# A change to a kernel

A Trainium2 kernel in raw Bass. Each change is traced through the code before it is run; then its result is given, and at the end why.

## The inputs

The reference program's inputs, by name, type and shape:

~~~text
x: float32 [6250, 256]
src: int32 [106250]
dst: int32 [106250]
edge_type_8: int32 [106250]
edge_weight1: float32 [106250, 1]
L0_gnn_weight: float32 [4, 256, 256]
L0_gnn_w_comp: float32 [8, 4]
L0_gnn_loop_weight: float32 [256, 256]
L0_gnn_h_bias: float32 [256]
L0_ffn_gate_w: float32 [256, 16]
L0_ffn_gate_b: float32 [16]
L0_ffn_w1: float32 [16, 256, 512]
L0_ffn_b1: float32 [16, 512]
L0_ffn_w2: float32 [16, 512, 256]
L0_ffn_b2: float32 [16, 256]
L0_ffn_gamma: float32 [256]
L0_ffn_beta: float32 [256]
~~~

## The kernel

This version passes the check below. Parts that the changes do not touch are left out, as marked.

~~~python
from contextlib import ExitStack
import concourse.bass as bass
from concourse import mybir
F32 = mybir.dt.float32
I32 = mybir.dt.int32
U32 = mybir.dt.uint32
ALU = mybir.AluOpType
ACT = mybir.ActivationFunctionType
AX = mybir.AxisListType
N_NODES = 6250
N_EDGES = 106250
D = 256
RELS = 8
BASES = 4
EXPERTS = 16
FF = 512
EPS = 1e-5
P = 128
TILE = 125
TILES = N_NODES // TILE
assert TILE * TILES == N_NODES
EDGE_COLS = 832
EDGES_PAD = P * EDGE_COLS
LAST_COLS = N_EDGES - (P - 1) * EDGE_COLS
BLOCK = 32
BLOCKS = EDGE_COLS // BLOCK
CHUNKS = 2
ROUND = CHUNKS * P
# ... lines 29 to 34 stand in the diff
MAX_ROUNDS = EDGES_PAD // ROUND + MIN_ROUNDS
WAVES = 2
WAVE_TILES = [23, 27]
WAVE_START = [0, 23]
assert sum(WAVE_TILES) == TILES
CAP = (-(-max(WAVE_TILES) * TILE // P) + 1) * P
REGIONS = EXPERTS * CAP
# ... lines 42 to 44 left out
MOE = [RING * (TILES - MIX_FROM),
       -(-((2 * WAVE_TILES[1] * TILE + EXPERTS * (P - 1)) // P) // RING) * RING]
assert MOE[0] >= (2 * WAVE_TILES[0] * TILE + EXPERTS * (P - 1)) // P
MOE_ALL = sum(MOE)
# ... lines 49 to 56 stand in the diff
def build(nc, x, src, dst, etype, eweight, basis, comp, loop_w, h_bias, gate_w, gate_b, w_cat,
          gamma, beta, out):
    ctx = ExitStack()
    with ctx:
        def sb(name, shape, dt=F32):
            return ctx.enter_context(nc.sbuf_tensor(name, shape, dt))
        def sem(name):
            return ctx.enter_context(nc.semaphore(name))
# ... lines 65 to 69 left out
        pair_d = dram("pair_d", (N_NODES, 2 * D))
        disp_d = [dram(f"disp{w}_d", (REGIONS + P + 1, D)) for w in range(WAVES)]
        moe_d = [dram(f"moe{w}_d", (MOE[w] * P, D)) for w in range(WAVES)]
        ident = sb("ident", [P, P])
        ones = sb("ones", [P, P])
        row0 = sb("row0", [P, P])
        before = sb("before", [P, P])
        zeros = sb("zeros", [P, D])
# ... lines 78 to 85 left out
        gam = sb("gam", [P, D])
        bet = sb("bet", [P, D])
        src_i = sb("src_i", [P, EDGE_COLS], I32)
        dst_i = sb("dst_i", [P, EDGE_COLS], I32)
        et_i = sb("et_i", [P, EDGE_COLS], I32)
        nrm = sb("nrm", [P, EDGE_COLS])
        meta = sb("meta", [P, EDGE_COLS, 3], I32)
        tail_meta = sb("tail_meta", [P, (META_ROWS - EDGES_PAD) // P, 3], I32)
        meta_f = meta[:, :, :].bitcast(F32)
        bmin = sb("bmin", [P, BLOCKS])
        bmax = sb("bmax", [P, BLOCKS])
        bid = sb("bid", [P, BLOCKS])
        bidr = sb("bidr", [P, BLOCKS])
        tlo = sb("tlo", [P, TILES])
        candA = sb("candA", [P, TILES, BLOCKS])
        candB = sb("candB", [P, TILES, BLOCKS])
        ends = sb("ends", [P, 2 * TILES])
        ends1 = sb("ends1", [2 * TILES, 1])
# ... lines 104 to 110 left out
        comp_s = sb("comp_s", [P, RELS * BASES])
        bas = sb("bas", [P, BASES, 2, D])
        w_rel = sb("w_rel", [P, 2, RELS, D])
        xin = [sb(f"xin{i}", [TILE, D]) for i in range(2)]
# ... lines 115 to 120 left out
        hr = [sb(f"hr{i}", [TILE, RELS * D]) for i in range(2)]
# ... lines 122 to 154 left out
        padr_i = [sb(f"padr_i{w}", [TILE, EXPERTS], I32) for w in range(WAVES)]
# ... lines 156 to 166 left out
        xd = [sb(f"xd{i}", [P, D]) for i in range(RING)]
        xdT = [sb(f"xdT{i}", [P, 2, P]) for i in range(RING)]
        w_s = [sb(f"w_s{i}", [P, W_COLS]) for i in range(RING)]
        hT = [sb(f"hT{i}", [P, 4, P]) for i in range(RING)]
# ... lines 171 to 187 stand in the diff
        h_p = bank[5:8]
        const_loaded = sem("const_loaded")
        edges_loaded = sem("edges_loaded")
        basis_loaded = sem("basis_loaded")
        pool_const = sem("pool_const")
        pads_set = sem("pads_set")
        zeros_set = sem("zeros_set")
        meta_built = sem("meta_built")
        nrm_copied = sem("nrm_copied")
        meta_stored = sem("meta_stored")
        zero_rows = sem("zero_rows")
        ends_ready = sem("ends_ready")
        ends_turned = sem("ends_turned")
        ends_max = sem("ends_max")
        ends_back = sem("ends_back")
        ranges_ready = sem("ranges_ready")
        w_ready = sem("w_ready")
        x_loaded = [sem(f"x_loaded{i}") for i in range(2)]
        var_ready = sem("var_ready")
        std_ready = sem("std_ready")
        xn_ready = sem("xn_ready")
# ... lines 209 to 217 left out
        gathered = [[sem(f"gathered{q}_{c}") for c in range(CHUNKS)] for q in range(PHASES)]
# ... lines 219 to 235 left out
        rank_done = sem("rank_done")
# ... lines 237 to 242 stand in the diff
        w_loaded = [sem(f"w_loaded{i}") for i in range(RING)]
# ... lines 244 to 250 left out
        moe_stored = [sem(f"moe_stored{w}") for w in range(WAVES)]
# ... lines 252 to 265 stand in the diff
            u1 = eng.snap((r >> (PHASES.bit_length() - 1)) + 1, min_val=1, max_val=TILES * MAX_ROUNDS)
            q = eng.snap(r & (PHASES - 1), min_val=0, max_val=PHASES - 1)
# ... lines 268 to 290 left out
        def all_tiles(eng, one, peel=False):
# ... lines 292 to 303 left out
            with eng.Fori(MIX_FROM + 1 + peel, TILES) as t:
# ... lines 305 to 316 stand in the diff
                             ).then_inc(edges_loaded, 16)
                sp.dma_start(dst_t[P - 1:P, 0:LAST_COLS],
                             src_t[(P - 1) * EDGE_COLS:N_EDGES].rearrange("(p c) -> p c", p=1)
                             ).then_inc(edges_loaded, 16)
# ... lines 321 to 325 left out
            sp.dma_start(gam[:, :], gamma.rearrange("(a o) -> a o", a=1).to_broadcast([P, D])).then_inc(const_loaded, 16)
            sp.dma_start(bet[:, :], beta.rearrange("(a o) -> a o", a=1).to_broadcast([P, D])).then_inc(const_loaded, 16)
            def load_x(t, i):
                sp.dma_start(xin[i][:, :], x[bass.ds(t * TILE, TILE), :]).then_inc(x_loaded[i], 16)
            def store_h(t, i):
                sp.wait_ge(xnT_ready, t + 1)
                sp.dma_start(xnT_d[bass.ds(t * P, P), :], xnT[i][:, :, :].rearrange("p k n -> p (k n)")
                             ).then_inc(xnT_stored[i], 16)
                sp.wait_ge(h_out_act, 2 * t + 2)
                sp.wait_ge(h_out_dve, 2 * t + 2)
                sp.dma_start(h_d[bass.ds(t * TILE * RELS, TILE * RELS), :].rearrange("(n r) o -> n (r o)", r=RELS),
                             hr[i][:, :]).then_inc(h_stored[i], 16)
            def store_edges():
                sp.wait_ge(meta_built, 1)
                sp.wait_ge(nrm_copied, 1)
                sp.dma_start(meta_d[0:EDGES_PAD, :].rearrange("(p c) f -> p (c f)", p=P),
                             meta[:, :, :].rearrange("p c f -> p (c f)")).then_inc(meta_stored, 16)
                sp.dma_start(meta_d[EDGES_PAD:META_ROWS, :].rearrange("(p c) f -> p (c f)", p=P),
                             tail_meta[:, :, :].rearrange("p c f -> p (c f)")).then_inc(meta_stored, 16)
# ... lines 345 to 361 stand in the diff
            sp.wait_ge(meta_stored, 32)
# ... lines 363 to 368 left out
            def load_meta(q, u1):
                e0 = sp.snap(edge, min_val=0, max_val=META_ROWS - ROUND)
                sp.wait_ge(phase_free[q], u1)
                sp.dma_start(m_s[q][:, :], meta_d[bass.ds(e0, ROUND), :].rearrange("(p c) f -> p (c f)", p=P)
                             ).then_inc(meta_loaded[q], 16)
                sp.reg_add(edge, edge, ROUND)
# ... lines 375 to 403 stand in the diff
            nc.gpsimd.memset(row0[:, :], 0.0)
# ... lines 405 to 426 left out
            pool.drain().then_inc(pool_const, 1)
# ... lines 428 to 439 left out
            def scatter(t, w):
# ... lines 441 to 443 left out
                for k in range(2):
                    nc.gpsimd.indirect_dma_start(
                        out=disp_d[w], out_offset=bass.IndirectOffsetOnAxis(ap=slots[:, k:k + 1], axis=0),
# ... lines 447 to 453 stand in the diff
            scatter(TILES - 2, 1)
            scatter(TILES - 1, 1)
            def gather_y(t, i, w):
                pool.wait_ge(sl_ready, t + 1)
# ... lines 458 to 479 stand in the diff
                nc.scalar.activation(sd[i][:, :], mv[i][:, 1:2], ACT.Sqrt, bias=eps[0:TILE, :]).then_inc(std_ready, 1)
            def act_h(t, i, warm):
                act.wait_ge(xnT_done, t + 1)
                if warm:
                    act.wait_ge(xnT_stored[i], (t // 2) * 16)
                nc.scalar.copy(xnT[i][:, :, :].rearrange("p k n -> p (k n)"), bank[4 + i][:, 0:2 * TILE]
                               ).then_inc(xnT_ready, 1)
            def act_out(t, i, warm):
                if warm:
                    act.wait_ge(h_stored[i], (t // 2) * 16)
                for j in (0, 2):
# ... lines 491 to 513 stand in the diff
                act.dma_start(xd[k][:, :], disp_d[w][bass.ds(row, P), :]).then_inc(xd_loaded[k], 16)
            def load_weights(i, k):
                word = act.value_load(moe_t[0:1, bass.ds(i, 1)], min_val=0, max_val=REGIONS * 32 + 31)
                expert = act.snap((word >> 1) & (EXPERTS - 1), min_val=0, max_val=EXPERTS - 1)
                act.dma_start(w_s[k][:, :], w_cat[bass.ds(expert * P, P), :], cond=(word & 1) == 1
                              ).then_inc(w_loaded[k], 16)
            def act_turn(i, k):
                act.wait_ge(xdT_done, i + 1)
                nc.scalar.copy(xdT[k][:, :, :].rearrange("p k n -> p (k n)"), xdT_p[:, 0:2 * P]).then_inc(xdT_ready, 1)
            def act_relu(i, k):
                act.wait_ge(mm1_done, i + 1)
                for f in range(4):
                    last = nc.scalar.activation(hT[k][:, f, :], h_p[k][:, f * P:(f + 1) * P], ACT.Relu,
                                                bias=w_s[k][:, W_B1 + f:W_B1 + f + 1])
                last.then_inc(hT_ready, 1)
            def store_rows(i, k, w, j):
                act.wait_ge(yo_ready, i + 1)
                act.dma_start(moe_d[w][bass.ds(j * P, P), :], yo[k][:, :]).then_inc(yo_stored[k], 16)
            def finish_std(t):
                act.wait_ge(var2_ready, t + 1)
                nc.scalar.activation(sd_c[:, :], mv_c[:, 1:2], ACT.Sqrt, bias=eps[0:TILE, :]).then_inc(std2_ready, 1)
            def finish_send(t, warm):
                act.wait_ge(xn2_ready, t + 1)
                if warm:
                    for k in range(2):
                        act.wait_ge(sent[k], t * 16)
                nc.scalar.copy(send[:, :], pair[:, 1, :]).then_inc(send_ready, 1)
# ... lines 541 to 543 left out
            def finish_turn(t):
                act.wait_ge(x2T_done, t + 1)
                nc.scalar.copy(xn2T[:, :, :].rearrange("p k n -> p (k n)"), x2T_p[:, 0:2 * TILE]).then_inc(x2T_ready, 1)
            def act_tile(t, w1, w2, m, warm, last=False):
# ... lines 548 to 560 left out
                if not last:
                    act.wait_ge(agg_open, t + 1)
                    act.dma_start(xT_c[:, :], xnT_d[bass.ds(t * P + P, P), :]).then_inc(xTc_loaded, 16)
# ... lines 564 to 568 left out
                act.dma_start(x_c[:, :], x[bass.ds(t * TILE, TILE), :]).then_inc(xc_loaded, 16)
# ... lines 570 to 587 left out
            act.wait_ge(moe_table, 1)
            for k in range(2):
                act.wait_ge(sent[k], 16 * w1)
            with act.Fori(w1 + 2, MIX_FROM) as t:
                act_tile(t, 1, 1, None, True)
                for j in range(EXPERTS // GAP_TILES):
                    e = (t - (w1 + 2)) * (EXPERTS // GAP_TILES) + j
                    r = act.value_load(padr_i[0][0:1, bass.ds(e, 1)], min_val=0, max_val=REGIONS - P)
                    act.dma_start(disp_d[0][bass.ds(r, P), :], zeros[:, :]).then_inc(gaps_zeroed, 16)
            act.wait_ge(gaps_zeroed, 16 * EXPERTS)
# ... lines 598 to 601 left out
            with act.Fori(MIX_FROM + 1, TILES - 1) as t:
                act_tile(t, 1, 1, t - MIX_FROM, True)
            act_tile(TILES - 1, 1, 1, ITERS_A - 1, True, last=True)
# ... lines 605 to 619 stand in the diff
            load_weights(MOE[0], 0)
            def e_std(t, i):
# ... lines 622 to 631 stand in the diff
                    seam = isinstance(m, int) and m == 0
                    act_turn(s, k)
                    if ahead:
# ... lines 635 to 640 left out
                    if ahead or k < RING - 1:
# ... lines 642 to 649 stand in the diff
            act.nop(nofuse=True).then_inc(moe_stored[0], 1)
            with act.Fori(1, ITERS_B - 1) as m:
# ... lines 652 to 655 left out
            store_rows(MOE_ALL - 1, RING - 1, 1, MOE[1] - 1)
# ... lines 657 to 670 stand in the diff
            v.memset(src_i[96:P, :], 0).then_inc(pads_set, 1)
            v.memset(dst_i[96:P, :], NO_NODE).then_inc(pads_set, 1)
            v.memset(et_i[96:P, :], 0).then_inc(pads_set, 1)
            v.memset(nrm[96:P, :], 0.0).then_inc(pads_set, 1)
# ... lines 675 to 681 left out
                v.memset(seen[w][:, :], 0.0)
# ... lines 683 to 703 stand in the diff
                dve.drain()
                v.bn_aggr(mv[i][:, :], st[i][:, :]).then_inc(var_ready, 1)
            def dve_xn(t, i):
                dve.wait_ge(std_ready, t + 1)
                v.reciprocal(rs[i][:, :], sd[i][:, :])
                dve.drain()
                v.tensor_scalar(xn[i][:, :], xin[i][:, :], mv[i][:, 0:1], rs[i][:, :], ALU.subtract, ALU.mult
                                ).then_inc(xn_ready, 1)
            def dve_out(t, i, warm):
                if warm:
                    dve.wait_ge(h_stored[i], (t // 2) * 16)
# ... lines 715 to 744 stand in the diff
                v.tensor_scalar(has[:, :], er[:, 0:TILES], 0.5, None, ALU.is_ge)
                v.tensor_scalar(fst[:, :], er[:, 0:TILES], -1.0, BIG, ALU.mult, ALU.add)
                dve.drain()
                v.tensor_tensor(fst[:, :], fst[:, :], has[:, :], ALU.mult)
                dve.drain()
                v.tensor_scalar(start_t[:, :], fst[:, :], float(BLOCK), None, ALU.mult)
                v.tensor_tensor(rnf[:, :], er[:, TILES:2 * TILES], fst[:, :], ALU.subtract)
                dve.drain()
                v.tensor_scalar(rni[:, :], rnf[:, :], float(ROUND // BLOCK - 1), None, ALU.add)
                dve.drain()
                v.tensor_scalar(rni[:, :], rni[:, :], (ROUND // BLOCK).bit_length() - 1, None,
                                ALU.arith_shift_right)
# ... lines 757 to 781 stand in the diff
                dve.wait_ge(meta_loaded[q], u1 * 16)
                for c in range(CHUNKS):
                    last = v.tensor_scalar(hot[q][:, c, :], iota_n[:, :], m_f[q][:, 3 * c + 1:3 * c + 2],
                                           m_f[q][:, 3 * c + 2:3 * c + 3], ALU.is_equal, ALU.mult)
                last.then_inc(hot_ready[q], 1)
            def residual(t, warm):
# ... lines 788 to 796 left out
                v.bn_aggr(mv_c[:, :], st_c[:, :]).then_inc(var2_ready, 1)
            def norm2(t):
# ... lines 799 to 804 left out
                v.tensor_tensor(pair[:, 0, :], pair[:, 0, :], bet[0:TILE, :], ALU.add).then_inc(pair_ready, 1)
            def pick(t):
# ... lines 807 to 819 left out
                v.tensor_tensor(both[0:TILE, :], oh[:, 0, :], oh[:, 1, :], ALU.add).then_inc(both_ready, 1)
            def place(t, w, warm):
                dve.wait_ge(rank_done, t + 1)
                if warm:
                    for k in range(2):
                        dve.wait_ge(sent[k], t * 16)
# ... lines 826 to 836 left out
            def add_b2(i, k, warm, uses=0):
# ... lines 838 to 840 left out
                v.tensor_tensor(yo[k][:, :], y_p[:, 0:D], w_s[k][:, W_B2:W_B2 + D], ALU.add).then_inc(yo_ready, 1)
            def expert_table(w):
                n, at = MOE[w], w * MOE[0]
                dve.wait_ge(count_done, w + 1)
                v.tensor_copy(cnt[:, :], rank_p[0:TILE, 64 + 32 * w:64 + 32 * w + EXPERTS])
# ... lines 846 to 852 stand in the diff
                dve.drain()
                v.tensor_tensor_scan(cum[:, :], ones[0:TILE, 0:EXPERTS], nt_f[:, :], 0.0, ALU.mult, ALU.add)
                v.tensor_scalar(step[:, :], nt_f[:, :], -float(P), float(CAP), ALU.mult, ALU.add)
# ... lines 856 to 876 left out
                dve.drain().then_inc(moe_table, 1)
# ... lines 878 to 932 left out
            v.reciprocal(wt[:, 0, :], wden[:, :])
            dve.drain()
            v.tensor_tensor(wt[:, 1, :], wt[:, 1, :], wt[:, 0, :], ALU.mult)
# ... lines 936 to 967 stand in the diff
                    buf = (k - 2) % RING
# ... lines 969 to 980 stand in the diff
            with dve.Fori(2, ITERS_B) as m:
                b_iteration(m)
# ... lines 983 to 1013 stand in the diff
            def turn(dst_p, rows_, n):
                for k in range(2):
                    last = nc.tensor.transpose(dst_p[:, k * n:(k + 1) * n], rows_[:, k * P:(k + 1) * P],
                                               ident[0:n, 0:n])
                return last
            pe.wait_ge(pool_const, 1)
            def pe_turn(t, i):
                pe.wait_ge(xn_ready, t + 1)
                turn(bank[4 + i], xn[i], TILE).then_inc(xnT_done, 1)
# ... lines 1023 to 1028 stand in the diff
                        pe.wait_ge(h_out_dve, 2 * t - 1 + j // 2)
                    for k in range(2):
                        last = mm(bank[j][0:TILE, :], xnT[i][:, k, :],
                                  w_rel[:, k, 2 * j:2 * j + 2, :].rearrange("p r o -> p (r o)"),
# ... lines 1033 to 1055 stand in the diff
            pe.wait_ge(const_loaded, 96)
# ... lines 1057 to 1080 left out
            def count(w):
                pe.wait_ge(slots_ready, WAVE_START[w] + WAVE_TILES[w])
                mm(rank_p[0:TILE, 64 + 32 * w:64 + 32 * w + EXPERTS], ones[:, 0:TILE], seen[w][:, :],
                   start=True, stop=True).then_inc(count_done, 1)
            def turn_rows(i, k, use):
                pe.wait_ge(xd_loaded[k], (use + 1) * 16)
# ... lines 1087 to 1089 left out
            def up(i, k, use):
                pe.wait_ge(xdT_ready, i + 1)
                pe.wait_ge(w_loaded[k], (use + 1) * 16)
# ... lines 1093 to 1114 left out
            def pe_tile(t, w1, w2, m, warm):
# ... lines 1116 to 1138 left out
                mm(agg[0:TILE, 0:D], row0[:, 0:TILE], hb[:, :], start=False, stop=True).then_inc(agg_done, 1)
# ... lines 1140 to 1175 left out
~~~

## The check

Each version is built for the chip and then run in the instruction-level simulator with its race detector on. The run must end, and the outputs must be finite and agree with the reference within bounds. A version can fail by a data race, a semaphore race, a deadlock, NaN or inf, wrong values, a read of memory that it has not written, or a refusal by the build. The simulator fills memory that was never written with NaN and refuses most reads of bytes that still belong to an earlier tile.

## Change 1, to the kernel above

~~~diff
--- before.py
+++ after.py
@@ -29,6 +29,8 @@
 META_ROWS = EDGES_PAD + ROUND * 8
 NO_NODE = N_NODES + TILE - 1
 BIG = float(P * BLOCKS)
+B_FROM = 10
+ENDS_AT = 7
 PHASES = 8
 SINGLE = 7
 MIN_ROUNDS = SINGLE + 1
@@ -49,8 +51,10 @@
 ITERS_A = MOE[0] // RING
 ITERS_B = MOE[1] // RING
 assert WAVE_TILES[0] <= ITERS_B
-E_USES = [WAVE_TILES[0] + (WAVE_TILES[1] + 1) // 2, WAVE_TILES[1] // 2]
-assert WAVE_TILES[1] % 2 == 1
+E_BUFS = 4
+E_FIRST = WAVE_TILES[0] - 1
+E_PAIRS = (TILES - E_FIRST) // 2
+assert E_FIRST + 2 * E_PAIRS == TILES and E_PAIRS % 2 == 0
 W_B1 = 2 * FF + 4 * D
 W_B2 = W_B1 + 4
 W_COLS = W_B2 + D
@@ -171,17 +175,16 @@
         yo = [sb(f"yo{i}", [P, D]) for i in range(RING)]
         wt = sb("wt", [TILE, 2, TILES])
         wden = sb("wden", [TILE, TILES])
-        sl_e = [sb(f"sl_e{i}", [TILE, 2], I32) for i in range(2)]
-        y_e = [[sb(f"y_e{i}_{k}", [TILE, D]) for k in range(2)] for i in range(2)]
-        pr_e = [sb(f"pr_e{i}", [TILE, 2, D]) for i in range(2)]
-        acc_e = [sb(f"acc_e{i}", [TILE, D]) for i in range(2)]
-        o_e = [sb(f"o_e{i}", [TILE, D]) for i in range(2)]
-        st_e = [sb(f"st_e{i}", [TILE, 6]) for i in range(2)]
-        mv_e = [sb(f"mv_e{i}", [TILE, 2]) for i in range(2)]
-        sd_e = [sb(f"sd_e{i}", [TILE, 1]) for i in range(2)]
-        rs_e = [sb(f"rs_e{i}", [TILE, 1]) for i in range(2)]
-        nm_e = [sb(f"nm_e{i}", [TILE, 1]) for i in range(2)]
-        z_e = [sb(f"z_e{i}", [TILE, D]) for i in range(2)]
+        sl_e = [sb(f"sl_e{i}", [TILE, 2], I32) for i in range(E_BUFS)]
+        y_e = [[w_rel[0:TILE, k, i, :] for k in range(2)] for i in range(E_BUFS)]
+        acc_e = [w_rel[0:TILE, 0, E_BUFS + i, :] for i in range(E_BUFS)]
+        o_e = [w_rel[0:TILE, 1, E_BUFS + i, :] for i in range(E_BUFS)]
+        xb_e = [hr[0][:, i * D:(i + 1) * D] for i in range(E_BUFS)]
+        ln_e = [hr[0][:, (E_BUFS + i) * D:(E_BUFS + i + 1) * D] for i in range(E_BUFS)]
+        st_e = [sb(f"st_e{i}", [TILE, 6]) for i in range(E_BUFS)]
+        mv_e = [sb(f"mv_e{i}", [TILE, 2]) for i in range(E_BUFS)]
+        sd_e = [sb(f"sd_e{i}", [TILE, 1]) for i in range(E_BUFS)]
+        rs_e = [sb(f"rs_e{i}", [TILE, 1]) for i in range(E_BUFS)]
         bank = [ctx.enter_context(nc.psum_tensor(f"bank{i}", [P, 512], F32)) for i in range(8)]
         agg = bank[0]
         x2T_p, lg_p, rank_p, y_p, xdT_p = bank[1], bank[2], bank[2], bank[3], bank[4]
@@ -237,6 +240,7 @@
         slots_ready = sem("slots_ready")
         sent = [sem(f"sent{k}") for k in range(2)]
         count_done = sem("count_done")
+        region_ends = sem("region_ends")
         moe_table = sem("moe_table")
         gaps_zeroed = sem("gaps_zeroed")
         xd_loaded = [sem(f"xd_loaded{i}") for i in range(RING)]
@@ -252,14 +256,13 @@
         exp_done = sem("exp_done")
         gap_ready = sem("gap_ready")
         sl_ready = sem("sl_ready")
-        y_loaded = [[sem(f"y_loaded{i}_{k}") for k in range(2)] for i in range(2)]
-        pr_loaded = [sem(f"pr_loaded{i}") for i in range(2)]
+        y_loaded = [[sem(f"y_loaded{i}_{k}") for k in range(2)] for i in range(E_BUFS)]
+        ln_loaded = [sem(f"ln_loaded{i}") for i in range(E_BUFS)]
+        xb_loaded = [sem(f"xb_loaded{i}") for i in range(E_BUFS)]
         mixed = sem("mixed")
         std3_ready = sem("std3_ready")
-        scale_ready = sem("scale_ready")
-        z_ready = sem("z_ready")
         o_ready = sem("o_ready")
-        o_stored = [sem(f"o_stored{i}") for i in range(2)]
+        o_stored = [sem(f"o_stored{i}") for i in range(E_BUFS)]
         block = ctx.enter_context(nc.Block())
         def by_phase(eng, counter, body):
             r = eng.snap(counter, min_val=0, max_val=TILES * MAX_ROUNDS)
@@ -305,12 +308,12 @@
                 one(t, 1, 1, t - MIX_FROM, True)
         @block.sync
         def _(sp):
+            for i in range(2):
+                sp.dma_start(xin[i][:, :], x[i * TILE:(i + 1) * TILE, :]).then_inc(x_loaded[i], 16)
             sp.dma_start(bas[:, :, :, :].rearrange("p b k o -> p (b k) o"),
                          basis.rearrange("b (k p) o -> p (b k) o", p=P)).then_inc(basis_loaded, 16)
             sp.dma_start(comp_s[:, :], comp.rearrange("(a r) b -> a (r b)", a=1).to_broadcast([P, RELS * BASES])
                          ).then_inc(basis_loaded, 16)
-            for i in range(2):
-                sp.dma_start(xin[i][:, :], x[i * TILE:(i + 1) * TILE, :]).then_inc(x_loaded[i], 16)
             sp.wait_ge(pads_set, 4)
             for dst_t, src_t in ((src_i, src), (dst_i, dst), (et_i, etype), (nrm, eweight)):
                 sp.dma_start(dst_t[0:P - 1, :], src_t[0:(P - 1) * EDGE_COLS].rearrange("(p c) -> p c", p=P - 1)
@@ -345,17 +348,20 @@
                 for w in range(WAVES):
                     sp.dma_start(disp_d[w][REGIONS:REGIONS + P, :], zeros[:, :]).then_inc(zero_rows, 16)
             def b_tile(t, i):
-                sp.wait_ge(xn_ready, t + 1)
-                load_x(t + 2, i)
+                sp.wait_ge(xn_ready, t + 2)
+                load_x(t + 3, 1 - i)
                 store_h(t, i)
+            sp.wait_ge(xn_ready, 1)
+            load_x(2, 0)
             b_tile(0, 0)
             b_tile(1, 1)
             store_edges()
-            with sp.Fori(1, TILES // 2 - 1) as m:
+            with sp.Fori(1, TILES // 2 - 2) as m:
                 for i in range(2):
                     b_tile(2 * m + i, i)
-            for i in range(2):
-                store_h(TILES - 2 + i, i)
+            b_tile(TILES - 4, 0)
+            for i in range(3):
+                store_h(TILES - 3 + i, 1 - i % 2)
             for i in range(2):
                 sp.wait_ge(xnT_stored[i], 16 * (TILES // 2))
                 sp.wait_ge(h_stored[i], 16 * (TILES // 2))
@@ -375,29 +381,46 @@
             with sp.Fori(0, TILES) as t:
                 sp.reg_mov(edge, sp.value_load(start_t[0:1, bass.ds(t, 1)], min_val=0, max_val=EDGES_PAD))
                 tile_rounds(sp, rnd, t, load_meta)
-            def load_pair(t, i):
-                sp.dma_start(pr_e[i][:, :, :].rearrange("n a o -> n (a o)"), pair_d[bass.ds(t * TILE, TILE), :]
-                             ).then_inc(pr_loaded[i], 16)
+            sp.wait_ge(region_ends, 2)
+            for k in range(2):
+                sp.wait_ge(sent[k], 16 * TILES)
+            for e in range(0, EXPERTS // 2):
+                r = sp.value_load(padr_i[1][0:1, e:e + 1], min_val=0, max_val=REGIONS - P)
+                sp.dma_start(disp_d[1][bass.ds(r, P), :], zeros[:, :]).then_inc(gaps_zeroed, 16)
+            def load_ln(t, i):
+                sp.dma_start(ln_e[i], pair_d[bass.ds(t * TILE, TILE), D:2 * D]).then_inc(ln_loaded[i], 16)
+            def load_xb(t, i):
+                sp.dma_start(xb_e[i], pair_d[bass.ds(t * TILE, TILE), 0:D]).then_inc(xb_loaded[i], 16)
             def store_out(t, i):
                 sp.wait_ge(o_ready, t + 1)
-                sp.dma_start(out[bass.ds(t * TILE, TILE), :], o_e[i][:, :]).then_inc(o_stored[i], 16)
+                sp.dma_start(out[bass.ds(t * TILE, TILE), :], o_e[i]).then_inc(o_stored[i], 16)
             sp.wait_ge(pair_stored, 16 * TILES)
-            load_pair(0, 0)
-            with sp.Fori(0, WAVE_TILES[0]) as t:
+            for i in range(1, E_BUFS):
+                load_ln(E_FIRST + i, i)
+                load_xb(E_FIRST + i, i)
+            load_ln(0, 0)
+            load_xb(0, 0)
+            with sp.Fori(0, E_FIRST) as t:
                 store_out(t, 0)
-                load_pair(t + 1, 0)
-            first = WAVE_START[1]
-            load_pair(first + 1, 1)
-            with sp.Fori(0, (WAVE_TILES[1] - 3) // 2) as m:
-                for i in range(2):
-                    store_out(2 * m + first + i, i)
-                    load_pair(2 * m + first + 2 + i, i)
-            store_out(TILES - 3, 0)
-            load_pair(TILES - 1, 0)
-            store_out(TILES - 2, 1)
-            store_out(TILES - 1, 0)
-            sp.wait_ge(o_stored[0], 16 * E_USES[0])
-            sp.wait_ge(o_stored[1], 16 * E_USES[1])
+                load_ln(t + 1, 0)
+                load_xb(t + 1, 0)
+            def out_pair(m, q, ahead):
+                t = E_FIRST + 2 * m
+                if ahead:
+                    sp.wait_ge(mixed, t + 2)
+                    for b in range(2):
+                        load_ln(t + 4 + b, 2 * q + b)
+                for b in range(2):
+                    store_out(t + b, 2 * q + b)
+                    if ahead:
+                        load_xb(t + 4 + b, 2 * q + b)
+            with sp.Fori(0, E_PAIRS // 2 - 1) as j:
+                for q in range(2):
+                    out_pair(2 * j + q, q, True)
+            for q in range(2):
+                out_pair(E_PAIRS - 2 + q, q, False)
+            for i in range(E_BUFS):
+                sp.wait_ge(o_stored[i], 16 * (E_PAIRS // 2 + (E_FIRST if i == 0 else 0)))
         @block.gpsimd
         def _(pool):
             nc.gpsimd.memset(ident[:, :], 0.0)
@@ -447,7 +470,7 @@
                         in_=send[:, :], in_offset=None).then_inc(sent[k], 16)
             def pool_tile(t, w1, w2, m, warm):
                 def between(p):
-                    if p == 1 and w2 is not None:
+                    if p == SINGLE - 1 and w2 is not None:
                         scatter(t - 2, w2)
                 tile_rounds(pool, rnd, t, gather, between)
             all_tiles(pool, pool_tile)
@@ -458,22 +481,20 @@
                 pool.nop(nofuse=True)
                 for k in range(2):
                     nc.gpsimd.indirect_dma_start(
-                        out=y_e[i][k][:, :], out_offset=None, in_=moe_d[w],
+                        out=y_e[i][k], out_offset=None, in_=moe_d[w],
                         in_offset=bass.IndirectOffsetOnAxis(ap=sl_e[i][:, k:k + 1], axis=0),
                     ).then_inc(y_loaded[i][k], 16)
             pool.wait_ge(moe_stored[0], 1)
-            with pool.Fori(0, WAVE_TILES[0]) as t:
+            with pool.Fori(0, E_FIRST + 1) as t:
                 gather_y(t, 0, 0)
             pool.wait_ge(moe_stored[1], 1)
-            with pool.Fori(0, WAVE_TILES[1] // 2) as m:
-                for i in range(2):
-                    gather_y(2 * m + WAVE_START[1] + i, i, 1)
-            gather_y(TILES - 1, 0, 1)
+            for i in range(1, E_BUFS):
+                gather_y(E_FIRST + i, i, 1)
+            with pool.Fori(0, E_PAIRS // 2 - 1) as j:
+                for i in range(E_BUFS):
+                    gather_y(E_BUFS * j + E_FIRST + E_BUFS + i, i, 1)
         @block.scalar
         def _(act):
-            act.wait_ge(edges_loaded, 128)
-            nc.scalar.copy(meta_f[:, :, 2], nrm[:, :])
-            act.drain().then_inc(nrm_copied, 1)
             act.wait_ge(zeros_set, 1)
             def act_std(t, i):
                 act.wait_ge(var_ready, t + 1)
@@ -491,23 +512,25 @@
                     act.wait_ge(h_done, 4 * t + j + 1)
                     nc.scalar.copy(hr[i][:, j * 512:(j + 1) * 512], bank[j][0:TILE, :]).then_inc(h_out_act, 1)
             act_std(0, 0)
+            act_std(1, 1)
             act_h(0, 0, False)
-            act_std(1, 1)
-            act_h(1, 1, False)
-            act_out(0, 0, False)
-            act_std(2, 0)
-            act_h(2, 0, True)
-            act_out(1, 1, False)
-            with act.Fori(1, TILES // 2 - 1) as m:
-                for i in range(2):
-                    t = 2 * m + i
-                    act_std(t + 1, 1 - i)
-                    act_h(t + 1, 1 - i, True)
-                    act_out(t, i, True)
-            act_std(TILES - 1, 1)
-            act_h(TILES - 1, 1, True)
-            act_out(TILES - 2, 0, True)
-            act_out(TILES - 1, 1, True)
+            for t in range(TILES):
+                if t == B_FROM:
+                    with act.Fori(B_FROM // 2, TILES // 2 - 1) as m:
+                        for i in range(2):
+                            act_std(2 * m + i + 2, i)
+                            act_h(2 * m + i + 1, 1 - i, True)
+                            act_out(2 * m + i, i, True)
+                if t < B_FROM or t >= TILES - 2:
+                    if t + 2 < TILES:
+                        act_std(t + 2, t % 2)
+                    if t + 1 < TILES:
+                        act_h(t + 1, (t + 1) % 2, t >= 1)
+                    act_out(t, t % 2, t >= 2)
+                    if t == 0:
+                        act.wait_ge(edges_loaded, 128)
+                        nc.scalar.copy(meta_f[:, :, 2], nrm[:, :])
+                        act.drain().then_inc(nrm_copied, 1)
             def load_rows(i, k, w):
                 word = act.value_load(moe_t[0:1, bass.ds(i, 1)], min_val=0, max_val=REGIONS * 32 + 31)
                 row = act.snap(word >> 5, min_val=0, max_val=REGIONS + 1)
@@ -605,15 +628,16 @@
             finish_std(TILES - 1)
             finish_send(TILES - 1, True)
             finish_turn(TILES - 1)
-            act.wait_ge(moe_table, 2)
-            for k in range(2):
-                act.wait_ge(sent[k], 16 * TILES)
-            with act.Fori(0, EXPERTS) as e:
-                r = act.value_load(padr_i[1][0:1, bass.ds(e, 1)], min_val=0, max_val=REGIONS - P)
-                act.dma_start(disp_d[1][bass.ds(r, P), :], zeros[:, :]).then_inc(gaps_zeroed, 16)
             act.wait_ge(gap_ready, 1)
             nc.scalar.activation(wt[:, 1, :], gap[:, :], ACT.Exp).then_inc(exp_done, 1)
             nc.scalar.activation(sd_e[0][:, :], eps[0:TILE, :], ACT.Sqrt)
+            act.wait_ge(region_ends, 2)
+            for k in range(2):
+                act.wait_ge(sent[k], 16 * TILES)
+            for e in range(EXPERTS // 2, EXPERTS):
+                r = act.value_load(padr_i[1][0:1, e:e + 1], min_val=0, max_val=REGIONS - P)
+                act.dma_start(disp_d[1][bass.ds(r, P), :], zeros[:, :]).then_inc(gaps_zeroed, 16)
+            act.wait_ge(moe_table, 2)
             act.wait_ge(gaps_zeroed, 16 * EXPERTS * WAVES)
             for k in range(RING):
                 load_rows(MOE[0] + k, k, 1)
@@ -622,10 +646,6 @@
                 act.wait_ge(mixed, t + 1)
                 nc.scalar.activation(sd_e[i][:, :], mv_e[i][:, 1:2], ACT.Sqrt, bias=eps[0:TILE, :]
                                      ).then_inc(std3_ready, 1)
-            def e_scale(t, i):
-                act.wait_ge(scale_ready, t + 1)
-                nc.scalar.activation(z_e[i][:, :], acc_e[i][:, :], ACT.Identity, bias=nm_e[i][:, :],
-                                     scale=rs_e[i][:, :]).then_inc(z_ready, 1)
             def b_iteration(m, ahead):
                 for k in range(RING):
                     s = RING * m + MOE[0] + k
@@ -642,8 +662,6 @@
                         load_weights(s + 1, (k + 1) % RING)
                     if k == 0 and not seam:
                         e_std(m - 1, 0)
-                    if k == 1 and not seam:
-                        e_scale(m - 1, 0)
             b_iteration(0, True)
             for k in range(RING):
                 act.wait_ge(yo_stored[k], 16 * (ITERS_A + (1 if k == 0 else 0)))
@@ -657,14 +675,9 @@
             for k in range(RING):
                 act.wait_ge(yo_stored[k], 16 * (ITERS_A + ITERS_B))
             act.nop(nofuse=True).then_inc(moe_stored[1], 1)
-            e_std(WAVE_TILES[0] - 1, 0)
-            e_scale(WAVE_TILES[0] - 1, 0)
-            with act.Fori(0, WAVE_TILES[1] // 2) as m:
-                for i in range(2):
-                    e_std(2 * m + WAVE_START[1] + i, i)
-                    e_scale(2 * m + WAVE_START[1] + i, i)
-            e_std(TILES - 1, 0)
-            e_scale(TILES - 1, 0)
+            with act.Fori(0, E_PAIRS // 2) as j:
+                for i in range(E_BUFS):
+                    e_std(E_BUFS * j + E_FIRST + i, i)
         @block.vector
         def _(dve):
             v = nc.vector
@@ -683,21 +696,7 @@
             v.memset(tail_meta[:, :, :], 0)
             dve.drain().then_inc(zeros_set, 1)
             v.memset(tail_meta[:, :, :].bitcast(F32)[:, :, 1], float(NO_NODE))
-            dve.wait_ge(basis_loaded, 32)
-            for b in range(BASES):
-                for r in range(RELS):
-                    c = comp_s[:, r * BASES + b:r * BASES + b + 1]
-                    if b == 0:
-                        v.tensor_scalar(w_rel[:, :, r, :], bas[:, b, :, :], c, None, ALU.mult)
-                    else:
-                        v.scalar_tensor_tensor(w_rel[:, :, r, :], bas[:, b, :, :], c, w_rel[:, :, r, :],
-                                               ALU.mult, ALU.add)
-                dve.drain()
-            dve.drain().then_inc(w_ready, 1)
-            dve.wait_ge(edges_loaded, 128)
-            v.scalar_tensor_tensor(meta[:, :, 0], src_i[:, :], float(RELS), et_i[:, :], ALU.mult, ALU.add)
-            v.tensor_copy(meta_f[:, :, 1], dst_i[:, :])
-            dve.drain().then_inc(meta_built, 1)
+            dve.wait_ge(pool_const, 1)
             def dve_x(t, i):
                 dve.wait_ge(x_loaded[i], (t // 2 + 1) * 16)
                 v.bn_stats(st[i][:, :], xin[i][:, :])
@@ -715,30 +714,50 @@
                 for j in (1, 3):
                     dve.wait_ge(h_done, 4 * t + j + 1)
                     v.tensor_copy(hr[i][:, j * 512:(j + 1) * 512], bank[j][0:TILE, :]).then_inc(h_out_dve, 1)
-            def edge_ranges():
-                v.tensor_reduce(bmin[:, :], meta_f[:, :, 1].rearrange("p (b e) -> p b e", e=BLOCK), AX.X, ALU.min)
-                v.tensor_reduce(bmax[:, :], meta_f[:, :, 1].rearrange("p (b e) -> p b e", e=BLOCK), AX.X, ALU.max)
-                dve.wait_ge(pool_const, 1)
-                dve.drain()
-                t_b = tlo[:, :].unsqueeze(2).to_broadcast([P, TILES, BLOCKS])
-                v.tensor_tensor(candA[:, :, :], bmax[:, :].unsqueeze(1).to_broadcast([P, TILES, BLOCKS]), t_b,
-                                ALU.is_ge)
-                v.tensor_tensor(candB[:, :, :], bmin[:, :].unsqueeze(1).to_broadcast([P, TILES, BLOCKS]), t_b,
-                                ALU.subtract)
-                dve.drain()
+            def relation_weights(j):
+                for b in range(BASES):
+                    for r in (2 * j, 2 * j + 1):
+                        c = comp_s[:, r * BASES + b:r * BASES + b + 1]
+                        if b == 0:
+                            v.tensor_scalar(w_rel[:, :, r, :], bas[:, b, :, :], c, None, ALU.mult)
+                        else:
+                            v.scalar_tensor_tensor(w_rel[:, :, r, :], bas[:, b, :, :], c, w_rel[:, :, r, :],
+                                                   ALU.mult, ALU.add)
+                    dve.drain()
+                dve.drain().then_inc(w_ready, 1)
+            t_b = tlo[:, :].unsqueeze(2).to_broadcast([P, TILES, BLOCKS])
+            def over_tiles(a):
+                return a[:, :].unsqueeze(1).to_broadcast([P, TILES, BLOCKS])
+            def edge_records():
+                dve.wait_ge(edges_loaded, 128)
+                v.scalar_tensor_tensor(meta[:, :, 0], src_i[:, :], float(RELS), et_i[:, :], ALU.mult, ALU.add)
+                v.tensor_copy(meta_f[:, :, 1], dst_i[:, :])
+                dve.drain().then_inc(meta_built, 1)
+            def block_ends():
+                by_block = meta_f[:, :, 1].rearrange("p (b e) -> p b e", e=BLOCK)
+                v.tensor_reduce(bmin[:, :], by_block, AX.X, ALU.min)
+                v.tensor_reduce(bmax[:, :], by_block, AX.X, ALU.max)
+                dve.drain()
+            def reaches_up():
+                v.tensor_tensor(candA[:, :, :], over_tiles(bmax), t_b, ALU.is_ge)
+                v.tensor_tensor(candB[:, :, :], over_tiles(bmin), t_b, ALU.subtract)
+                dve.drain()
+            def may_hold():
                 v.scalar_tensor_tensor(candA[:, :, :], candB[:, :, :], TILE - 0.5, candA[:, :, :], ALU.is_lt, ALU.mult)
                 dve.drain()
-                v.tensor_tensor(candB[:, :, :], candA[:, :, :],
-                                bidr[:, :].unsqueeze(1).to_broadcast([P, TILES, BLOCKS]), ALU.mult)
-                dve.drain()
+                v.tensor_tensor(candB[:, :, :], candA[:, :, :], over_tiles(bidr), ALU.mult)
+                dve.drain()
+            def first_blocks():
                 v.tensor_reduce(ends[:, 0:TILES], candB[:, :, :], AX.X, ALU.max)
                 dve.drain()
-                v.tensor_tensor(candB[:, :, :], candA[:, :, :],
-                                bid[:, :].unsqueeze(1).to_broadcast([P, TILES, BLOCKS]), ALU.mult)
-                dve.drain()
+                v.tensor_tensor(candB[:, :, :], candA[:, :, :], over_tiles(bid), ALU.mult)
+                dve.drain()
+            def last_blocks():
                 v.tensor_reduce(ends[:, TILES:2 * TILES], candB[:, :, :], AX.X, ALU.max).then_inc(ends_ready, 1)
+            def over_partitions():
                 dve.wait_ge(ends_turned, 1)
                 v.tensor_reduce(ends1[:, :], bank[6][0:2 * TILES, 0:P], AX.X, ALU.max).then_inc(ends_max, 1)
+            def tile_ranges():
                 dve.wait_ge(ends_back, 1)
                 v.tensor_copy(er[:, :], bank[7][0:1, 0:2 * TILES])
                 dve.drain()
@@ -757,25 +776,29 @@
                 dve.drain()
                 v.tensor_scalar(rounds_t[:, :], rni[:, :], float(MIN_ROUNDS), None, ALU.max)
                 dve.drain().then_inc(ranges_ready, 1)
-            dve_x(0, 0)
-            dve_xn(0, 0)
-            dve_x(1, 1)
-            dve_xn(1, 1)
-            edge_ranges()
-            dve_out(0, 0, False)
-            dve_x(2, 0)
-            dve_xn(2, 0)
-            dve_out(1, 1, False)
-            with dve.Fori(1, TILES // 2 - 1) as m:
-                for i in range(2):
-                    t = 2 * m + i
-                    dve_x(t + 1, 1 - i)
-                    dve_xn(t + 1, 1 - i)
-                    dve_out(t, i, True)
-            dve_x(TILES - 1, 1)
-            dve_xn(TILES - 1, 1)
-            dve_out(TILES - 2, 0, True)
-            dve_out(TILES - 1, 1, True)
+            parts = [edge_records, block_ends, reaches_up, may_hold, first_blocks, last_blocks, over_partitions,
+                     tile_ranges]
+            assert len(parts) <= B_FROM
+            for t in range(2):
+                dve_x(t, t)
+                dve_xn(t, t)
+            dve.wait_ge(basis_loaded, 32)
+            for j in range(RELS // 2):
+                relation_weights(j)
+            for t in range(TILES):
+                if t == B_FROM:
+                    with dve.Fori(B_FROM // 2, TILES // 2 - 1) as m:
+                        for i in range(2):
+                            dve_x(2 * m + i + 2, i)
+                            dve_xn(2 * m + i + 2, i)
+                            dve_out(2 * m + i, i, True)
+                if t < B_FROM or t >= TILES - 2:
+                    if t + 2 < TILES:
+                        dve_x(t + 2, t % 2)
+                        dve_xn(t + 2, t % 2)
+                    dve_out(t, t % 2, t >= 2)
+                    if t < len(parts):
+                        parts[t]()
             rnd = dve.alloc_register("rnd_dve")
             dve.reg_mov(rnd, 0)
             def one_hots(q, u1):
@@ -846,7 +869,7 @@
                 dve.drain()
                 v.tensor_tensor(padr_i[w][:, :], cnt[:, :], region[0:TILE, :], ALU.add)
                 v.tensor_scalar(cnt_i[:, :], cnt[:, :], float(P - 1), None, ALU.add)
-                dve.drain()
+                dve.drain().then_inc(region_ends, 1)
                 v.tensor_scalar(nt_i[:, :], cnt_i[:, :], P.bit_length() - 1, None, ALU.arith_shift_right)
                 dve.drain()
                 v.tensor_copy(nt_f[:, :], nt_i[:, :])
@@ -936,32 +959,34 @@
             def ready_slots(t, i):
                 dve.drain()
                 v.tensor_copy(sl_e[i][:, :], moe_row[:, bass.ds(t * 2, 2)]).then_inc(sl_ready, 1)
-            def mix(t, i, use):
-                for k in range(2):
-                    dve.wait_ge(y_loaded[i][k], (use + 1) * 16)
-                dve.wait_ge(pr_loaded[i], (use + 1) * 16)
-                v.scalar_tensor_tensor(acc_e[i][:, :], y_e[i][0][:, :], wt[:, 0, bass.ds(t, 1)], pr_e[i][:, 1, :],
-                                       ALU.mult, ALU.add)
-                dve.drain()
-                v.scalar_tensor_tensor(acc_e[i][:, :], y_e[i][1][:, :], wt[:, 1, bass.ds(t, 1)], acc_e[i][:, :],
-                                       ALU.mult, ALU.add)
-                dve.drain()
-                v.bn_stats(st_e[i][:, :], acc_e[i][:, :])
-                dve.drain()
-                v.bn_aggr(mv_e[i][:, :], st_e[i][:, :]).then_inc(mixed, 1)
-            def scales(t, i):
-                dve.wait_ge(std3_ready, t + 1)
-                v.reciprocal(rs_e[i][:, :], sd_e[i][:, :])
-                dve.drain()
-                v.scalar_tensor_tensor(nm_e[i][:, :], mv_e[i][:, 0:1], -1.0, rs_e[i][:, :], ALU.mult, ALU.mult
-                                       ).then_inc(scale_ready, 1)
-            def emit(t, i, use):
-                dve.wait_ge(z_ready, t + 1)
-                v.tensor_tensor(z_e[i][:, :], z_e[i][:, :], gam[0:TILE, :], ALU.mult)
-                dve.drain()
-                if not (isinstance(use, int) and use == 0):
-                    dve.wait_ge(o_stored[i], use * 16)
-                v.tensor_tensor(o_e[i][:, :], z_e[i][:, :], pr_e[i][:, 0, :], ALU.add).then_inc(o_ready, 1)
+            def mix(tiles):
+                dve.drain()
+                for t, i, use in tiles:
+                    dve.wait_ge(ln_loaded[i], (use + 1) * 16)
+                    dve.wait_ge(y_loaded[i][0], (use + 1) * 16)
+                    v.scalar_tensor_tensor(acc_e[i], y_e[i][0], wt[:, 0, bass.ds(t, 1)], ln_e[i], ALU.mult, ALU.add)
+                dve.drain()
+                for t, i, use in tiles:
+                    dve.wait_ge(y_loaded[i][1], (use + 1) * 16)
+                    v.scalar_tensor_tensor(acc_e[i], y_e[i][1], wt[:, 1, bass.ds(t, 1)], acc_e[i], ALU.mult, ALU.add)
+                dve.drain()
+                for t, i, use in tiles:
+                    v.bn_stats(st_e[i][:, :], acc_e[i])
+                dve.drain()
+                for t, i, use in tiles:
+                    v.bn_aggr(mv_e[i][:, :], st_e[i][:, :]).then_inc(mixed, 1)
+            def emit(tiles):
+                for t, i, use in tiles:
+                    v.scalar_tensor_tensor(acc_e[i], acc_e[i], mv_e[i][:, 0:1], gam[0:TILE, :], ALU.subtract, ALU.mult)
+                    dve.wait_ge(std3_ready, t + 1)
+                    v.reciprocal(rs_e[i][:, :], sd_e[i][:, :])
+                dve.drain()
+                for t, i, use in tiles:
+                    dve.wait_ge(xb_loaded[i], (use + 1) * 16)
+                    if not (isinstance(use, int) and use == 0):
+                        dve.wait_ge(o_stored[i], use * 16)
+                    v.scalar_tensor_tensor(o_e[i], acc_e[i], rs_e[i][:, :], xb_e[i], ALU.mult, ALU.add
+                                           ).then_inc(o_ready, 1)
             def b_iteration(m):
                 seam = isinstance(m, int) and m == 0
                 for k in range(RING):
@@ -969,12 +994,10 @@
                     add_b2(RING * m + MOE[0] + k - 2, buf, True, m + ITERS_A + (0 if k == 2 else -1))
                     if not seam:
                         if k == 0:
-                            mix(m - 1, 0, m - 1)
+                            mix([(m - 1, 0, m - 1)])
                             ready_slots(m, 0)
-                        if k == 1:
-                            scales(m - 1, 0)
                         if k == 2:
-                            emit(m - 1, 0, m - 1)
+                            emit([(m - 1, 0, m - 1)])
             ready_slots(0, 0)
             b_iteration(0)
             b_iteration(1)
@@ -983,31 +1006,26 @@
             assert WAVE_TILES[0] == ITERS_B
             add_b2(MOE_ALL - 2, RING - 2, True, ITERS_A + ITERS_B - 1)
             add_b2(MOE_ALL - 1, RING - 1, True, ITERS_A + ITERS_B - 1)
-            t0, u0 = WAVE_START[1], WAVE_TILES[0]
-            mix(t0 - 1, 0, u0 - 1)
-            ready_slots(t0, 0)
-            ready_slots(t0 + 1, 1)
-            scales(t0 - 1, 0)
-            emit(t0 - 1, 0, u0 - 1)
-            def two_tiles(m, ahead):
-                mix(t0 + 1 + 2 * m, 1, m)
+            def pair_of(m, j, q):
+                return [(E_FIRST + 2 * m + b, 2 * q + b, j + (E_FIRST if q == b == 0 else 0)) for b in range(2)]
+            def e_pair(j, q, ahead):
+                m = 2 * j + q
+                mix(pair_of(m, j, q))
                 if ahead:
-                    ready_slots(t0 + 3 + 2 * m, 1)
-                emit(t0 + 2 * m, 0, u0 + m)
-                scales(t0 + 1 + 2 * m, 1)
-                mix(t0 + 2 + 2 * m, 0, u0 + m + 1)
-                if ahead:
-                    ready_slots(t0 + 4 + 2 * m, 0)
-                emit(t0 + 1 + 2 * m, 1, m)
-                scales(t0 + 2 + 2 * m, 0)
-            mix(t0, 0, u0)
-            ready_slots(t0 + 2, 0)
-            scales(t0, 0)
-            two_tiles(0, True)
-            with dve.Fori(1, WAVE_TILES[1] // 2 - 1) as m:
-                two_tiles(m, True)
-            two_tiles(WAVE_TILES[1] // 2 - 1, False)
-            emit(TILES - 1, 0, E_USES[0] - 1)
+                    for t, i, _ in pair_of(m + 2, j + 1, q):
+                        ready_slots(t, i)
+                if not (isinstance(m, int) and m == 0):
+                    emit(pair_of(m - 1, j if q else j - 1, 1 - q))
+            for i in range(1, E_BUFS):
+                ready_slots(E_FIRST + i, i)
+            for m in range(4):
+                e_pair(m // 2, m % 2, True)
+            with dve.Fori(2, E_PAIRS // 2 - 1) as j:
+                for q in range(2):
+                    e_pair(j, q, True)
+            for q in range(2):
+                e_pair(E_PAIRS // 2 - 1, q, False)
+            emit(pair_of(E_PAIRS - 1, E_PAIRS // 2 - 1, 1))
         @block.tensor
         def _(pe):
             mm = nc.tensor.matmul
@@ -1023,6 +1041,8 @@
             def pe_h(t, i, warm):
                 pe.wait_ge(xnT_ready, t + 1)
                 for j in range(4):
+                    if isinstance(t, int) and t == 0:
+                        pe.wait_ge(w_ready, j + 1)
                     if warm and j in (0, 2):
                         pe.wait_ge(h_out_act, 2 * t - 1 + j // 2)
                     if warm and j in (1, 3):
@@ -1033,23 +1053,23 @@
                                   start=(k == 0), stop=(k == 1))
                     last.then_inc(h_done, 1)
             pe_turn(0, 0)
-            pe.wait_ge(w_ready, 1)
-            pe_turn(1, 1)
-            pe_h(0, 0, False)
-            pe.wait_ge(ends_ready, 1)
-            nc.tensor.transpose(bank[6][0:2 * TILES, 0:P], ends[:, :], ident[:, :]).then_inc(ends_turned, 1)
-            pe.wait_ge(ends_max, 1)
-            nc.tensor.transpose(bank[7][0:1, 0:2 * TILES], ends1[:, :], ident[0:2 * TILES, 0:2 * TILES]
-                                ).then_inc(ends_back, 1)
-            pe_turn(2, 0)
-            pe_h(1, 1, True)
-            with pe.Fori(1, TILES // 2 - 1) as m:
-                for i in range(2):
-                    pe_turn(2 * m + i + 1, 1 - i)
-                    pe_h(2 * m + i, i, True)
-            pe_turn(TILES - 1, 1)
-            pe_h(TILES - 2, 0, True)
-            pe_h(TILES - 1, 1, True)
+            for t in range(TILES):
+                if t == B_FROM:
+                    with pe.Fori(B_FROM // 2, TILES // 2 - 1) as m:
+                        for i in range(2):
+                            pe_turn(2 * m + i + 1, 1 - i)
+                            pe_h(2 * m + i, i, True)
+                if t < B_FROM or t >= TILES - 2:
+                    if t + 1 < TILES:
+                        pe_turn(t + 1, (t + 1) % 2)
+                    if t == ENDS_AT:
+                        pe.wait_ge(ends_ready, 1)
+                        nc.tensor.transpose(bank[6][0:2 * TILES, 0:P], ends[:, :], ident[:, :]).then_inc(ends_turned, 1)
+                    if t == ENDS_AT + 1:
+                        pe.wait_ge(ends_max, 1)
+                        nc.tensor.transpose(bank[7][0:1, 0:2 * TILES], ends1[:, :], ident[0:2 * TILES, 0:2 * TILES]
+                                            ).then_inc(ends_back, 1)
+                    pe_h(t, t % 2, t >= 1)
             for q in range(PHASES):
                 pe.nop(nofuse=True).then_inc(phase_free[q], 1)
             pe.wait_ge(zeros_set, 1)
~~~

### Trace

1. Hunks in order.
- Constants: `B_FROM = 10`, `ENDS_AT = 7`, `E_BUFS = 4`, `E_FIRST = 22`, `E_PAIRS = 14`.
- Final-phase buffers: `y_e`, `acc_e`, `o_e` become views of `w_rel`; `xb_e`, `ln_e` become views of `hr[0]`; `z_e`, `nm_e`, `pr_e` go.
- Semaphores: `region_ends`, `ln_loaded`, `xb_loaded` are new; `y_loaded` and `o_stored` grow to four sets.
- SP: x loads come first; `b_tile` loads x three tiles ahead; half of the wave-1 gap zeroing moves here; the final loop runs on four buffers.
- Pool: the scatter moves to round 6; gathers run on four buffers.
- ACT: `act_std` runs two tiles ahead; the `nrm` copy moves behind tile 0; gap zeroing waits on `region_ends`; `e_scale` goes.
- DVE: `w_rel` is built in four parts; the `meta` columns and `edge_ranges` become eight `parts`; `mix` and `emit` take lists.
- PE: `w_ready` is waited per j; the two `ends` transposes move to t = 7 and 8 (banks 6, 7).

2. Semaphore count. Added: 1 + 4 + 8 + 2 = 15; removed: 2 + 2 = 4. The declarations are partly left out, so the total cannot be formed. The views need no new SBUF, and [125, 256] fp32 fits each `w_rel` and `hr[0]` slice.

3. `xin` slots. SP loads x(2) after `xn_ready >= 1`. `b_tile(t)` loads x(t+3) into slot 1-i after `xn_ready >= t+2`, the last read of x(t+1) in that slot. Tiles 0, 1, then m = 1..22 (t = 2..45), then `b_tile(46, 0)` loads x(49). The tail stores 47, 48, 49 use slots 1, 0, 1. Each slot gets 25 stores, matching `16 * (TILES // 2)`.

4. Does `dve_xn(t+2)` overwrite `xn[i]` before PE has transposed tile t? It waits `std_ready >= t+3`. On ACT the order is std0, std1, `act_h(0)`, std2, `act_h(1)`, and so on. `act_std(t+2)` always stands behind `act_h(t)`, which waits `xnT_done >= t+1`. That wait closes it. `sd[i]` is rewritten only after `var_ready` from a later DVE instruction, and `mv[i]` after a `dve.drain()`.

5. Banks 4 and 5. `pe_turn(t+1)` rewrites the bank of tile t-1. `pe_h(t-1)`, earlier on PE, waited `xnT_ready >= t`, so the ACT copy out of that bank is complete. `xnT[i]` is rewritten by `act_h(t+1)` after `xnT_done >= t+2`, a transpose issued behind `pe_h(t-1)`. The Trainium skill (PSUM) states that matmuls start and complete in program order.

6. Can the first phase cycle? `store_edges` on SP waits `meta_built`, given by `parts[0]` after `dve_out(0)`, and `nrm_copied`, given after `act_out(0)`. Before that, `b_tile(1, 1)` needs `xn_ready >= 3` (DVE t = 0) and `h_out_dve >= 4` (`dve_out(1)`). `dve_out(1)` follows `dve_x(3)`, and x(3) was issued in `b_tile(0)`. All can be met. PE at t = 7 waits `ends_ready` from `parts[5]`, which follows `dve_out(5)` and needs only `pe_h(5)`. `over_partitions` (DVE t = 6) waits `ends_turned`. PE reaches t = 7 through `pe_h(6)`, needing `dve_out(5)`, and `pe_turn(8)`, needing xn(8), made at DVE t = 6 before the part. `tile_ranges` (t = 7) waits `ends_back`; PE t = 8 needs `pe_turn(9)`, with xn(9) from DVE t = 7, and `pe_h(7)`, needing `dve_out(6)`. No cycle forms.

7. `meta` has two writers. ACT writes column 2 and DVE columns 0 and 1, both after `edges_loaded >= 128`. The elements are disjoint and `block_ends` reads column 1 only. The SP store waits for both writers. `w_ready` rises four times, each on a drain, and `pe_h(0)` step j reads relations 2j and 2j+1 after `w_ready >= j+1`.

8. `gaps_zeroed`. Wave 0 gives 256 from ACT, which waits for 256 in the middle of the tile loop. Could SP's increments fill that count? SP first waits `sent[k] >= 800`, which needs the send of tile 49, made by ACT after that wait. The total is 256 + 128 + 128 = 512, the value ACT waits for. `padr_i[1]` is written before the drain that raises `region_ends` to 2. The dropped `moe_table >= 2` wait returns before `load_rows`. The `gap_ready` wait now precedes it; its increment is left out.

9. Scatter at `p == SINGLE - 1 = 6`. `MIN_ROUNDS = 8` gives every tile that round. `tile_rounds`, the gather and the tile bodies are left out, so a cycle through `sent` cannot be traced.

10. Are `w_rel` and `hr[0]` free when reused? SP waits `h_stored[i] >= 400` before loading `ln_e` and `xb_e`. Those stores follow `h_out_*`, hence all `h_done`. Pool's first gather waits `moe_stored[0]`, and DVE has waited `h_done` for tile 49. No printed later line reads `w_rel` or `hr`.

11. Buffer 0, tiles 0..21. DVE m = 1..22 runs `mix(m-1)`, `ready_slots(m)`, `emit(m-1)`. ACT runs `e_std(m-1)` for m = 1..22, given `ITERS_B = 23`. SP loads ln and xb of t+1 after `o_ready >= t+1`, up to tile 22. Pool gathers 0..22 from wave 0 after `sl_ready >= t+1`, which follows `mix(t-1)` and a drain. The counts agree: 22 uses before tile 22, and `pair_of` adds `E_FIRST`.

12. Tiles 22..49. `sl_ready` is 23 after the loop. Slots for 23, 24, 25 make it 26, then 26/27 and 28/29 follow in tile order, up to 49 at m = 11. Pool gathers 23..25, then j = 0..5 give 26..49 with buffer (t-22) mod 4. ACT covers 22..49. `mixed` and `o_ready` rise in tile order. For m = 2, q = 0, `emit(pair_of(1, 0, 1))` gives tiles 24, 25 at use 0; for m = 3 it gives 26 at use 23 and 27 at use 1. `o_stored[0]` ends at 29 × 16 and the others at 7 × 16, as SP waits.

13. Are the buffers overwritten early? `load_ln(t+4)` waits `mixed >= t+2`, after both reads of `ln_e`. `load_xb(t+4)` waits `o_ready`. `acc_e` of pair m is rewritten in `mix(m+2)` behind its opening drain, after `emit(m)`. `emit` reads `mv_e` as a pointer scalar, and the Trainium skill (VectorE) warns of stale same-engine reads. A drain lies between: `ready_slots` when ahead, otherwise the next `mix`. The last `emit` covers pair 13 (tiles 48, 49), mixed in `e_pair(6, 1, False)`. The `dve.drain()` inside `emit(pair 12)` follows that `bn_aggr`. `sd_e` is rewritten after `mixed`, behind the reciprocal and its drain.

14. One use per DMA semaphore. `ln_loaded[i]`, `xb_loaded[i]` and `y_loaded[i][k]` get their next DMA only after the consumer of the previous one has run. `o_stored[i]` is waited at use × 16 before `o_ready` releases the next store. In SP, `mixed >= t+2` precedes the wait on `o_ready`, which DVE gives one pair later; `mix(m+1)` needs ln of pair m+1, loaded at `out_pair(m-1)` or in the preload, so SP never blocks it.

15. Values and operands. `(acc - mean) * gam * rs + xb` equals the old `z * gam + pr[0]`. `ln` is columns D:2D and `xb` columns 0:D, as `pr_e[:, 1]` and `pr_e[:, 0]` were. All operands are fp32 SBUF starting at partition 0. Register use by eight unrolled `value_load` calls is a builder matter on which the Trainium skill does not say.

16. Weighing. No printed line shows a race, a cycle or a miscount. The riskiest new access is the gather into `y_e[0]` inside `w_rel`, rewritten each tile. It is closed by `pool.wait_ge(sl_ready, t + 1)` behind the drain in `ready_slots`. Open points are the later scatter, the semaphore total and registers. The forecast is a pass.

Verdict before the run: it passes the check (chance of passing: 66 in 100).

### Result

The version passed the check.

## Why change 1 passed

A near version failed with a data race:

~~~text
RaceCondition: Single-core race (core 0)
WRITE(w_rel) without proper synchronization with prior op READ(w_rel) which is DVE instruction #2759, but this WRITE is only synchronized with DVE instructions through #2758.
[cut]
~~~

From that version to this one:

~~~diff
--- before.py
+++ after.py
@@ -961,4 +961,5 @@
                 v.tensor_copy(sl_e[i][:, :], moe_row[:, bass.ds(t * 2, 2)]).then_inc(sl_ready, 1)
             def mix(tiles):
+                dve.drain()
                 for t, i, use in tiles:
                     dve.wait_ge(ln_loaded[i], (use + 1) * 16)
~~~

The weakest place is the reuse of `acc_e[i]`, a view of `w_rel`, in the paired final phase. `e_pair` ends with `emit` of the previous pair. Its last instructions, `v.scalar_tensor_tensor(o_e[i], acc_e[i], rs_e[i][:, :], xb_e[i], ...)`, read `acc_e`. The next `mix` writes those same two buffers.

The waits in `mix` do not cover that read. `ln_loaded` comes from `load_ln`, issued after `sp.wait_ge(mixed, t + 2)`, and `y_loaded` from a gather after `sl_ready`. Both increments precede the `emit`. Only the `dve.drain()` that opens `mix` orders the write behind the read.

The near version lacks it. The message does not name the pair. The added drain orders only the first `acc_e` writes of `mix`, and the only undrained DVE reads of those bytes are the `o_e` instructions of `emit`. In program order the first such pair is the read for tile 22 and the write for tile 26, both on buffer 0. "Through #2758" fits a read (#2759) that follows the drain inside `emit` with only semaphore waits between.

Tiles 0 to 22 were safe without the drain, since `load_ln(t + 1, 0)` follows the `o_ready` wait in `store_out`. In the kernel before the change, `load_pair` followed that same wait.

The rule comes from the message and the one-line diff: a VectorE write needs synchronization with an earlier VectorE instruction's read of the same bytes, even though both are on the same engine. The Trainium skill (VectorE: DVE Perf Modes) measures same-engine read-after-write only. The effect on a chip is not run.

The trace in hindsight. Step 13 decided it: "rewritten in `mix(m+2)` behind its opening drain" names the line that the near version lacks. It did not test that the `ln_loaded` and `y_loaded` waits leave the read uncovered. Step 16 ranked the `y_e[0]` gather as riskiest instead of the `acc_e` rewrite.

Step 6 says `parts[5]` "needs only `pe_h(5)`"; it also follows `dve_x(7)` and `dve_xn(7)`, which need x(7) and `act_std(7)`. No cycle results.

Steps 8, 9 and 10 and the last ACT trip in step 11 rested on left-out lines. The pass settles, for the build and the simulator, the semaphore total, the registers and the scatter at round 6.

To carry over. When a final loop is pipelined over more buffers and a load's wait moves to an earlier semaphore, check each buffer that one VectorE instruction reads and a later one rewrites. A drain, or a wait that covers that read, must stand between them.
